# Decoder block: gated recurrence, state-space branch, retention and top-two expert layer

A Trainium2 kernel in raw Bass, and a series of changes to it. Each change is traced through the code, then its result is given.

The kernel runs a token sequence in eight chunks of 16 time steps. In each chunk the PE, the scalar engine and the vector engine advance a recurrence step by step, and between the steps they fuse, normalize, project and mix tokens of the previous chunk and of the current chunk's first half through PSUM banks 4 to 7 (`FB`, `QB`, `TB`, `SC`). After the last chunk the vector engine computes the routing, gpsimd scatters token rows to `xin`, eight experts run over two sets of weight buffers, and gpsimd gathers the results for the final normalization. Every engine has its own program, and named semaphores with counted thresholds are what orders them, both for SBUF buffers and for the shared PSUM banks.

## The inputs

The reference program's inputs, by name, type and shape:

~~~text
x: float32 [16, 128, 256]
ctx_1024: float32 [16, 128, 256]
L0_attn_A: float32 [64, 64]
L0_attn_Bw: float32 [64, 256]
L0_attn_Bb: float32 [64]
L0_attn_Cw: float32 [256, 64]
L0_attn_Cb: float32 [256]
L0_attn_Dw: float32 [256, 256]
L0_attn_Db: float32 [256]
L0_attn_W_ih: float32 [384, 256]
L0_attn_b_ih: float32 [384]
L0_attn_W_hh: float32 [384, 128]
L0_attn_b_hh: float32 [384]
L0_attn_proj_w: float32 [256, 128]
L0_attn_proj_b: float32 [256]
L0_attn_gate_w: float32 [2, 256]
L0_attn_gate_b: float32 [2]
L0_xattn_Wq: float32 [256, 256]
L0_xattn_Wk: float32 [256, 256]
L0_xattn_Wv: float32 [256, 256]
L0_ffn_gate_w: float32 [256, 8]
L0_ffn_gate_b: float32 [8]
L0_ffn_w1: float32 [8, 256, 1024]
L0_ffn_b1: float32 [8, 1024]
L0_ffn_w2: float32 [8, 1024, 256]
L0_ffn_b2: float32 [8, 256]
~~~

## The kernel

This version passes the check below. Parts that the changes do not touch are left out, as marked.

~~~python
from contextlib import ExitStack
import concourse.bass as bass
from concourse import mybir
F32 = mybir.dt.float32
U32 = mybir.dt.uint32
ALU = mybir.AluOpType
ACT = mybir.ActivationFunctionType
AX = mybir.AxisListType
B, N, D = 16, 128, 256
SSM, RNN = 64, 128
FF, E = 1024, 8
S = B * N
CAP = int(1.25 * S / E)
SLOTS = E * CAP
P = 128
ST = P // B
TILES = S // P
CH = 2 * ST
CHUNKS = N // CH
HD = D // P
FK = FF // P
EPS = 1e-5
NRM_STEPS = TILES
CC = {}
# ... lines 25 to 30 left out
CW = _at
def mk_decoder_kernel(nc, xtok, xT, ctxT, consts, AT, BwT, Bb, CwE, DwT, W_ihT, b_gates, W_hhT, projT,
                      proj_b, gateT, gate_b, WqT, WkT, WvT, rgwT, rgb, w1, b1, w2, b2, out):
    xin = nc.dram_tensor("xin", (SLOTS, D), F32, kind="Internal").ap()
    yout = nc.dram_tensor("yout", (SLOTS + 1, D), F32, kind="Internal").ap()
    with ExitStack() as ctx:
        def sb(name, shape, dt=F32):
            return ctx.enter_context(nc.sbuf_tensor(name, shape, dt))
        def sem(name):
            return ctx.enter_context(nc.semaphore(name))
        cst = sb("cst", [P, CW])
        def con(name):
            return cst[:, CC[name][0]:CC[name][1]]
# ... lines 44 to 123 left out
        RG = 4
# ... lines 125 to 132 left out
        bank = [ctx.enter_context(nc.psum_tensor(f"bank{i}", [P, 512], F32)) for i in range(8)]
        RZ = bank[0:2]
        NS = bank[2:4]
        FB = bank[4]
        QB = bank[5]
        TB = bank[6]
        SC = bank[7]
        NW = 2 * ST * B
        names = ("w_load k_load a_load c_load z_load e_load ctx_load0 ctx_load1 ctx_load2 ctx_load3 xin0 xin1 xfin0 xfin1 xres0 xres1 "
                 "init_v init_p kv_mm k_mul k_rot kv_copy gsum gcent "
                 "in_done rz_ready ns_ready r_ready sg_ready npre_ready n_ready zh_ready h_done hs_done "
                 "fin_ready gx_ready fuse_a fuse_b stat1 var1 eps1 rstd1 x1_ready x1tr_ready x1T_ready "
                 "q_ready qmul_ready qr_ready sc_ready ret_ready pv_ready res_ready back_ready "
                 "stat2 var2 eps2 rstd2 x2_ready rt ract rmm "
                 "scat xe0 xe1 w1l0 w1l1 w2l0 w2l1 xtr_ready xeT_ready h_mm h_even h_odd y_mm yT_ready ytr_ready yt_ready yst0 yst1 zrow "
                 "ga0 ga1 ga2 ga3 c_a c_b stat3 var3 eps3 rstd3 o_ready ost0 ost1 ost2 ost3 g_done")
        q = {n: sem(n) for n in names.split()}
        def ev(ap):
            return ap.rearrange("p (c two) -> p c two", two=2)[:, :, 0]
        def od(ap):
            return ap.rearrange("p (c two) -> p c two", two=2)[:, :, 1]
        def h_of(j, s):
            return od(hist[j][:, s * 2 * B:(s + 1) * 2 * B])
        def prev(j, s):
            return (j, s - 1) if s else (1 - j, ST - 1)
# ... lines 158 to 164 left out
        def _(sp):
            def load_in(k, j, first=False):
                if not first:
                    sp.wait_ge(q["in_done"], k - 1)
                sp.dma_start(xin_t[j][:], xT_d[:, :, bass.ts(k, P)]).then_inc(q[f"xin{j}"], 16)
            def load_fin(k, j, first=False):
                if not first:
                    sp.wait_ge(q["fuse_b"], k - 1)
                sp.dma_start(xfin_t[j][:], xT_d[:, :, bass.ts(k, P)]).then_inc(q[f"xfin{j}"], 16)
                sp.dma_start(xres[j][:], xtok[bass.ts(k, P), :]).then_inc(q[f"xres{j}"], 16)
            load_in(0, 0, True)
            sp.dma_start(wih[:], W_ihT.rearrange("(h p) r -> p h r", p=P)).then_inc(q["w_load"], 16)
# ... lines 177 to 182 left out
            sp.dma_start(dw[:], DwT.rearrange("(h p) r -> p h r", p=P)).then_inc(q["w_load"], 16)
            sp.dma_start(pw[:], projT).then_inc(q["w_load"], 16)
            sp.dma_start(pb[:], proj_b).then_inc(q["w_load"], 16)
            sp.dma_start(cwe[:], CwE).then_inc(q["w_load"], 16)
            sp.dma_start(gw[:], gateT.rearrange("(h p) r -> p h r", p=P)).then_inc(q["w_load"], 16)
            sp.dma_start(gb[:], gate_b.to_broadcast([P, 2])).then_inc(q["w_load"], 16)
            sp.dma_start(wq[:], WqT.rearrange("(h p) r -> p h r", p=P)).then_inc(q["w_load"], 16)
# ... lines 190 to 192 left out
            sp.dma_start(rgbt[:], rgb.to_broadcast([P, E])).then_inc(q["w_load"], 16)
            sp.dma_start(b1t[:], b1).then_inc(q["w_load"], 16)
            sp.dma_start(b2t[:], b2).then_inc(q["w_load"], 16)
            for e in range(2):
                sp.dma_start(w1t[e][:], w1_d[:, e]).then_inc(q[f"w1l{e}"], 16)
                sp.dma_start(w2t[e][:], w2_d[:, e]).then_inc(q[f"w2l{e}"], 16)
            with sp.Fori(0, CHUNKS - 1) as g:
# ... lines 200 to 202 left out
                load_fin(2 * g + 3, 1)
            sp.wait_ge(q["scat"], 16 * 2 * TILES)
            def load_xe(e, j):
                sp.dma_start(xe[j][:, 0:2, :], xin[bass.ds(e * CAP, 2 * P), :].rearrange("(c p) d -> p c d", p=P)).then_inc(q[f"xe{j}"], 16)
                sp.dma_start(xe[j][0:CAP - 2 * P, 2, :], xin[bass.ds(e * CAP + 2 * P, CAP - 2 * P), :]).then_inc(q[f"xe{j}"], 16)
            def store_y(e, j):
                sp.wait_ge(q["yt_ready"], e + 1)
                sp.dma_start(yout[bass.ds(e * CAP, 2 * P), :].rearrange("(c p) d -> p c d", p=P), yt[j][:, 0:2, :]).then_inc(q[f"yst{j}"], 16)
                sp.dma_start(yout[bass.ds(e * CAP + 2 * P, CAP - 2 * P), :], yt[j][0:CAP - 2 * P, 2, :]).then_inc(q[f"yst{j}"], 16)
            load_xe(0, 0)
            load_xe(1, 1)
            with sp.Fori(0, E // 2 - 1) as i:
                for j in range(2):
                    e = 2 * i + j
                    sp.wait_ge(q["xtr_ready"], e + 1)
                    load_xe(e + 2, j)
                    sp.wait_ge(q["h_mm"], FK * (e + 1))
                    sp.dma_start(w1t[j][:], w1_d[:, e + 2]).then_inc(q[f"w1l{j}"], 16)
                    sp.wait_ge(q["y_mm"], e + 1)
                    sp.dma_start(w2t[j][:], w2_d[:, e + 2]).then_inc(q[f"w2l{j}"], 16)
                    store_y(e, j)
            store_y(E - 2, 0)
            store_y(E - 1, 1)
            with sp.Fori(0, TILES // RG) as i:
                for r in range(RG):
                    sp.wait_ge(q["o_ready"], RG * i + (r + 1))
                    sp.dma_start(out[bass.ts(RG * i + r, P), :], ot[r][:]).then_inc(q[f"ost{r}"], 16)
            for r in range(RG):
                sp.wait_ge(q[f"ost{r}"], 16 * (TILES // RG))
        @block.gpsimd
        def _(pool):
            def rot_k(i):
                pool.wait_ge(q["k_mul"], 4 * (i + 1))
                pool.tensor_tensor(kT[:, 0, bass.ts(i, 512)], ktm[:, 0, :], ktm[:, 1, :], ALU.subtract).then_inc(q["k_rot"], 1)
                pool.tensor_tensor(kT[:, 1, bass.ts(i, 512)], ktm[:, 2, :], ktm[:, 3, :], ALU.add).then_inc(q["k_rot"], 1)
            def rstd(var, eps, out_, ready, done, scratch, n):
                pool.wait_ge(var, n)
                pool.tensor_tensor(scratch[0], scratch[1], epst[:, 0:scratch[0].shape[-1]], ALU.add).then_inc(eps, 1)
                pool.wait_ge(eps, n)
                pool.tensor_tensor(out_, scratch[0], mhalf[:, 0:scratch[0].shape[-1]], ALU.pow).then_inc(done, 1)
            def rstd_1(n):
                rstd(q["var1"], q["eps1"], rs1[:], None, q["rstd1"], (ve1[:], mv1[:, 1:2]), n + 1)
            def rot_q(c):
                pool.wait_ge(q["qmul_ready"], c + 1)
                pool.tensor_tensor(qr[:, 0, :], tm[:, 0, :], tm[:, 1, :], ALU.subtract).then_inc(q["qr_ready"], 1)
                pool.tensor_tensor(qr[:, 1, :], tm[:, 2, :], tm[:, 3, :], ALU.add).then_inc(q["qr_ready"], 1)
            def rstd_2(c):
                rstd(q["var2"], q["eps2"], rs2[:], None, q["rstd2"], (ve2[:], mv2[:, :, 1]), c + 1)
            def iteration(g, has_prev):
                if has_prev:
                    rstd_1(2 * g - 1)
                    rot_q(g - 1)
                rstd_1(2 * g)
                if has_prev:
                    rstd_2(g - 1)
            pool.memset(ones[:], 1.0).then_inc(q["init_p"], 1)
            pool.memset(mhalf[:], -0.5).then_inc(q["init_p"], 1)
            pool.memset(epst[:], EPS).then_inc(q["init_p"], 1)
            pool.wait_ge(q["init_v"], INIT_V)
            pool.wait_ge(q["init_p"], INIT_P)
            for i in range(SLOTS // P):
                pool.dma_start(xin[i * P:(i + 1) * P, :], c1[:]).then_inc(q["zrow"], 16)
            pool.dma_start(yout[SLOTS:SLOTS + 1, :], c1[0:1, :]).then_inc(q["zrow"], 16)
            for i in range(4):
                rot_k(i)
# ... lines 268 to 272 left out
            rstd_2(CHUNKS - 1)
            pool.wait_ge(q["zrow"], 16 * (SLOTS // P + 1))
            pool.wait_ge(q["rt"], RT_SLOT)
            for k in range(TILES):
                for j in range(2):
                    pool.indirect_dma_start(
                        xin[:, :], bass.IndirectOffsetOnAxis(ap=slu[:, j, k:k + 1], axis=0), x2[:, k, :], None,
                        bounds_check=SLOTS - 1, oob_is_err=False).then_inc(q["scat"], 16)
            for j in range(2):
                pool.wait_ge(q[f"yst{j}"], 32 * (E // 2))
            def gather(k):
                if k >= RG:
                    pool.wait_ge(q["c_b"], k - RG + 1)
                for j in range(2):
                    pool.indirect_dma_start(
                        yg[k % RG][j][:], None, yout[:, :], bass.IndirectOffsetOnAxis(ap=slu[:, j, k:k + 1], axis=0),
                        bounds_check=SLOTS, oob_is_err=False).then_inc(q[f"ga{k % RG}"], 16)
            def rstd_3(k):
                rstd(q["var3"], q["eps3"], rs3[k % 2][:], None, q["rstd3"], (ve3[:], mv3[k % 2][:, 1:2]), k + 1)
# ... lines 292 to 300 left out
        def _(act):
            def rec(g, j, s):
                t = CH * g + ST * j + s
                act.wait_ge(q["rz_ready"], t + 1)
                nc.scalar.activation(od(rzb[:]), RZ[j][:, s * 2 * B:(s + 1) * 2 * B], ACT.Sigmoid).then_inc(q["r_ready"], 1)
                act.wait_ge(q["npre_ready"], t + 1)
                nc.scalar.activation(od(nb[:]), od(ub[:]), ACT.Tanh).then_inc(q["n_ready"], 1)
                nc.scalar.activation(sgb[:], NS[j][0:SSM, NW + s * B:NW + (s + 1) * B], ACT.Sigmoid, bias=bb[:]).then_inc(q["sg_ready"], 1)
            def gates(n):
                act.wait_ge(q["fin_ready"], n + 1)
                for i in range(2):
                    nc.scalar.activation(gxs[:, i:i + 1], TB[:, i:i + 1], ACT.Sigmoid, bias=gb[:, i:i + 1]).then_inc(q["gx_ready"], 1)
            def x1T_copy(c):
                act.wait_ge(q["x1tr_ready"], c + 1)
                for h in range(HD):
                    nc.scalar.copy(x1T[:, h, :], TB[:, h * 256:(h + 1) * 256]).then_inc(q["x1T_ready"], 1)
            def iteration(g, has_prev):
                for s in range(CH):
                    rec(g, s // ST, s % ST)
                    if has_prev and s == 1:
                        gates(2 * g - 1)
                    if has_prev and s == 4:
                        x1T_copy(g - 1)
                    if s == 9:
                        gates(2 * g)
# ... lines 326 to 328 left out
            for i in range(4):
                act.dma_start(ctxb[:, :, bass.ts(i, 512)], ctxT_d[:, :, bass.ts(i, 512)]).then_inc(q[f"ctx_load{i}"], 16)
            act.wait_ge(q["w_load"], 16 * n_w)
            for b in range(B):
                act.wait_ge(q["kv_mm"], 4 + b + 1)
                nc.scalar.copy(vt[:, b, :], bank[4 + b % 4][:, 0:D]).then_inc(q["kv_copy"], 1)
            act.wait_ge(q["init_v"], INIT_V)
            iteration(0, False)
            with act.Fori(1, CHUNKS) as g:
# ... lines 338 to 341 left out
            nc.scalar.activation(pe_[:], pe_[:], ACT.Exp).then_inc(q["ract"], 1)
            def expert(i, j):
                e = 2 * i + j
                act.wait_ge(q["xtr_ready"], e + 1)
                for h in range(HD):
                    nc.scalar.copy(xeT[j][:, h, :], bank[h][:, 0:CAP]).then_inc(q["xeT_ready"], 1)
                for f in range(0, FK, 2):
                    act.wait_ge(q["h_mm"], FK * e + f + 1)
                    nc.scalar.activation(hT[:, f, :], bank[2 + f % 4][:, 0:CAP], ACT.Relu,
                                         bias=b1t[:, bass.ds(e * FK + f, 1)]).then_inc(q["h_even"], 1)
                act.wait_ge(q["y_mm"], e + 1)
                for h in range(HD):
                    nc.scalar.activation(yT[:, h, :], bank[6 + h][:, 0:CAP], ACT.Identity,
                                         bias=b2t[:, bass.ds(e * HD + h, 1)]).then_inc(q["yT_ready"], 1)
            with act.Fori(0, E // 2) as i:
                for j in range(2):
                    expert(i, j)
        @block.tensor
        def _(pe):
            def mm(out_, lhsT, rhs, start=True, stop=True):
                return nc.tensor.matmul(out_, lhsT, rhs, start=start, stop=stop, skip_group_check=True)
            def project_in(n, j):
                pe.wait_ge(q[f"xin{j}"], 16 * ((n - j) // 2 + 1) if isinstance(n, int) else 8 * n + (16 - 8 * j))
                mm(RZ[j][:, 0:NW], bg[:], con("bsel")[0:6, 0:NW], True, False)
                mm(NS[j][:, 0:NW], bg[:], con("bsel")[0:6, NW:2 * NW], True, False)
# ... lines 367 to 376 left out
            def rec(g, j, s):
                t = CH * g + ST * j + s
                pj, ps = prev(j, s)
                h = h_of(pj, ps)
                pe.wait_ge(q["h_done"], t + 1)
                mm(RZ[j][:, s * 32:s * 32 + 16], whh[:, 0:RNN], h, False, False)
                mm(RZ[j][:, s * 32 + 16:s * 32 + 32], whh[:, RNN:2 * RNN], h, False, False).then_inc(q["rz_ready"], 1)
                pe.wait_ge(q["hs_done"], t + 1)
                mm(ev(NS[j][:, s * 32:s * 32 + 32]), whh[:, 2 * RNN:3 * RNN], h, False, False)
                mm(NS[j][0:SSM, NW + s * B:NW + (s + 1) * B], at_w[:], hsb[pj][0:SSM, ps * B:(ps + 1) * B], False, False).then_inc(q["ns_ready"], 1)
            def fin_a(n, j):
                pe.wait_ge(q[f"xfin{j}"], 16 * ((n - j) // 2 + 1) if isinstance(n, int) else 8 * n + (16 - 8 * j))
                if not isinstance(n, int) or n >= 1:
                    pe.wait_ge(q["fuse_b"], n)
                mm(FB[:, 0:D], hsb[j][:], cwe[:], True, False)
                for h in range(HD):
                    mm(FB[:, 0:D], xfin_t[j][:, h, :], dw[:, h, :], False, h == 1)
            def fin_b(n, j):
                if j == 1:
                    pe.wait_ge(q["x2_ready"], n)
                mm(FB[:, D:2 * D], h_hist(j), pw[:], False, False)
                mm(FB[:, D:2 * D], ones[0:1, :], pb[:], False, True)
                for h in range(HD):
                    last = mm(TB[:, 0:2], xfin_t[j][:, h, :], gw[:, h, :], h == 0, h == 1)
                last.then_inc(q["fin_ready"], 1)
            def h_hist(j):
                return od(hist[j][:])
            def x1_tr(c):
                pe.wait_ge(q["x1_ready"], 2 * c + 2)
                pe.wait_ge(q["x2_ready"], 2 * c + 1)
                for j in range(2):
                    for h in range(HD):
                        last = nc.tensor.transpose(TB[:, h * 256 + j * P:h * 256 + (j + 1) * P], x1[j][:, h * P:(h + 1) * P], ident)
                last.then_inc(q["x1tr_ready"], 1)
            def q_proj(c):
                pe.wait_ge(q["x1T_ready"], 2 * c + 2)
                for o in range(HD):
                    for h in range(HD):
                        last = mm(QB[:, o * 256:(o + 1) * 256], wq[:, h, o * P:(o + 1) * P], x1T[:, h, :], h == 0, h == 1)
                last.then_inc(q["q_ready"], 1)
            def scores(c, r, n):
                if r == 0:
                    pe.wait_ge(q["qr_ready"], 2 * c + 2)
                for b in range(r, r + n):
                    for h in range(HD):
                        last = mm(SC[:, b * CH:(b + 1) * CH], kT[:, h, b * N:(b + 1) * N],
                                  qr[:, h, :].rearrange("p (t b) -> p t b", b=B)[:, :, b], h == 0, h == 1)
                if r + n == B:
                    last.then_inc(q["sc_ready"], 1)
            def mix(c, r, n):
                if r == 0:
                    pe.wait_ge(q["ret_ready"], c + 1)
                for b in range(r, r + n):
                    for h in range(HD):
                        last = mm(QB[:, h * 256:(h + 1) * 256].rearrange("p (t b) -> p t b", b=B)[:, :, b],
                                  vt[:, b, h * P:(h + 1) * P], ret[:, b, :])
                if r + n == B:
                    last.then_inc(q["pv_ready"], 1)
            def back(c, back_gates):
                pe.wait_ge(q["res_ready"], 2 * c + 2)
                pe.wait_ge(q["gx_ready"], back_gates)
                for j in range(2):
                    for h in range(HD):
                        nc.tensor.transpose(TB[:, j * 256 + h * P:j * 256 + (h + 1) * P], sT[:, h, j * P:(j + 1) * P], ident)
                for j in range(2):
                    for h in range(HD):
                        last = mm(SC[:, 264 + j * 8:272 + j * 8], sT[:, h, j * P:(j + 1) * P], rgc[:, h, :], h == 0, h == 1)
                last.then_inc(q["back_ready"], 1)
            def iteration(g, has_prev, has_next):
                for s in range(CH):
                    rec(g, s // ST, s % ST)
                    if has_prev:
                        if s == 0:
                            fin_a(2 * g - 1, 1)
                        if s == 1:
                            fin_b(2 * g - 1, 1)
                    if s == 2:
                        project_in(2 * g + 1, 1)
                    if has_prev:
                        if s == 4:
                            x1_tr(g - 1)
                        if s == 5:
                            q_proj(g - 1)
                        if s in (7, 8, 9, 10):
                            scores(g - 1, 4 * (s - 7), 4)
                    if s == 8:
                        fin_a(2 * g, 0)
                    if s == 9:
                        fin_b(2 * g, 0)
                    if has_next and s == 11:
                        project_in(2 * g + 2, 0)
                    if has_prev:
                        if s in (12, 13, 14, 15):
                            mix(g - 1, 4 * (s - 12), 4)
                if has_prev:
                    back(g - 1, 4 * g + 2)
            pe.wait_ge(q["w_load"], 16 * n_w)
            pe.wait_ge(q["init_p"], INIT_P)
            pe.wait_ge(q["init_v"], INIT_V)
            for h in range(HD):
                last = mm(bank[2][:, 0:E], ones[:], rgw[:, h, :], h == 0, h == 1)
            last.then_inc(q["gsum"], 1)
            pe.wait_ge(q["k_load"], 32)
            pe.wait_ge(q["c_load"], 16)
            for i in range(4):
# ... lines 482 to 502 left out
            c = CHUNKS - 1
            fin_a(TILES - 1, 1)
            fin_b(TILES - 1, 1)
            x1_tr(c)
            q_proj(c)
            scores(c, 0, 8)
            scores(c, 8, 8)
            mix(c, 0, 8)
            mix(c, 8, 8)
            back(c, 2 * TILES)
            pe.wait_ge(q["rt"], RT_CUM)
            flat = [x[:].rearrange("p e k -> p (e k)") for x in (pre, msk, suf)]
            for i, name in enumerate(("le", "diag", "lt")):
                last = mm(bank[0][:, 0:E * TILES], con(name), flat[i], i == 0, i == 2)
            last.then_inc(q["rmm"], 1)
            pe.wait_ge(q["rt"], RT_SLOT)
            def expert(i, j, first):
                e = 2 * i + j
                pe.wait_ge(q[f"xe{j}"], 32 * i + 32)
                if not first:
                    pe.wait_ge(q["xeT_ready"], 2 * e)
                for c3 in range(3):
                    m = min(P, CAP - c3 * P)
                    for h in range(HD):
                        last = nc.tensor.transpose(bank[h][:, c3 * P:c3 * P + m], xe[j][0:m, c3, h * P:(h + 1) * P], ident[0:m, 0:m])
                last.then_inc(q["xtr_ready"], 1)
                pe.wait_ge(q["xeT_ready"], 2 * e + 2)
                pe.wait_ge(q[f"w1l{j}"], 16 * i + 16)
                for f in range(FK):
                    if f >= 4:
                        pe.wait_ge(q["h_odd" if f % 2 else "h_even"], FK // 2 * e + (f - 4) // 2 + 1)
                    for h in range(HD):
                        last = mm(bank[2 + f % 4][:, 0:CAP], w1t[j][:, h, f * P:(f + 1) * P], xeT[j][:, h, :], h == 0, h == 1)
                    last.then_inc(q["h_mm"], 1)
                pe.wait_ge(q["h_even"], FK // 2 * (e + 1))
                pe.wait_ge(q["h_odd"], FK // 2 * (e + 1))
                pe.wait_ge(q[f"w2l{j}"], 16 * i + 16)
                if not first:
                    pe.wait_ge(q["yt_ready"], e)
                for h in range(HD):
                    for f in range(FK):
                        last = mm(bank[6 + h][:, 0:CAP], w2t[j][:, f, h * P:(h + 1) * P], hT[:, f, :], f == 0, f == FK - 1)
                last.then_inc(q["y_mm"], 1)
                pe.wait_ge(q["yT_ready"], 2 * e + 2)
                for c3 in range(3):
                    m = min(P, CAP - c3 * P)
                    for h in range(HD):
                        w = c3 * D + h * P
                        last = nc.tensor.transpose(bank[6 + w // 512][0:m, w % 512:w % 512 + P], yT[:, h, c3 * P:c3 * P + m], ident)
                last.then_inc(q["ytr_ready"], 1)
            expert(0, 0, True)
            expert(0, 1, False)
# ... lines 555 to 558 left out
        def _(dve):
            def rec(g, j, s):
# ... lines 561 to 564 left out
                nc.vector.tensor_tensor_scan(ub[:], rzb[:, 0:2 * B], NS[j][:, s * 32:s * 32 + 32], 0.0,
                                             ALU.mult, ALU.add).then_inc(q["npre_ready"], 1)
                nc.vector.tensor_scalar(ev(mb[:]), od(rzb[:, 2 * B:4 * B]), -1.0, 1.0, ALU.mult, ALU.add).then_inc(q["zh_ready"], 1)
                nc.vector.tensor_tensor(od(mb[:]), od(rzb[:, 2 * B:4 * B]), h_of(pj, ps), ALU.mult).then_inc(q["zh_ready"], 1)
                dve.wait_ge(q["zh_ready"], 2 * t + 2)
                dve.wait_ge(q["n_ready"], t + 1)
                nc.vector.tensor_tensor_scan(hist[j][:, s * 32:(s + 1) * 32], nb[:], mb[:], 0.0, ALU.mult, ALU.add).then_inc(q["h_done"], 1)
                dve.wait_ge(q["sg_ready"], t + 1)
                nc.vector.scalar_tensor_tensor(hsb[j][0:SSM, s * B:(s + 1) * B], NS[j][0:SSM, NW + s * B:NW + (s + 1) * B], bb[:], sgb[:],
                                               ALU.add, ALU.mult).then_inc(q["hs_done"], 1)
            def fuse(n, j, part):
                if part == 0:
                    dve.wait_ge(q["gx_ready"], 2 * n + 2)
                    dve.wait_ge(q[f"xres{j}"], 16 * ((n - j) // 2 + 1) if isinstance(n, int) else 8 * n + (16 - 8 * j))
                    nc.vector.scalar_tensor_tensor(s1a[:], FB[:, 0:D], gxs[:, 0:1], xres[j][:], ALU.mult, ALU.add).then_inc(q["fuse_a"], 1)
                else:
                    dve.wait_ge(q["fuse_a"], n + 1)
                    nc.vector.scalar_tensor_tensor(s1b[:], FB[:, D:2 * D], gxs[:, 1:2], s1a[:], ALU.mult, ALU.add).then_inc(q["fuse_b"], 1)
            def stats_1(n):
                dve.wait_ge(q["fuse_b"], n + 1)
                nc.vector.bn_stats(st1[:], s1b[:]).then_inc(q["stat1"], 1)
                dve.wait_ge(q["init_v"], INIT_V)
                dve.wait_ge(q["stat1"], n + 1)
                nc.vector.bn_aggr(mv1[:], st1[:]).then_inc(q["var1"], 1)
            def norm_1(n, j):
                dve.wait_ge(q["rstd1"], n + 1)
                nc.vector.tensor_scalar(x1[j][:], s1b[:], mv1[:, 0:1], rs1[:], ALU.subtract, ALU.mult).then_inc(q["x1_ready"], 1)
            def rotate(c):
                dve.wait_ge(q["q_ready"], c + 1)
                col = bass.ts(c, CH)
                cs = con("cosq")[:, col].unsqueeze(2).to_broadcast([P, CH, B])
                sn = con("sinq")[:, col].unsqueeze(2).to_broadcast([P, CH, B])
                for i, (half, tab) in enumerate(((0, cs), (1, sn), (1, cs), (0, sn))):
                    last = nc.vector.tensor_tensor(tm[:, i, :].rearrange("p (t b) -> p t b", b=B),
                                                   QB[:, half * 256:(half + 1) * 256].rearrange("p (t b) -> p t b", b=B), tab, ALU.mult)
                last.then_inc(q["qmul_ready"], 1)
            def decay(c):
                dve.wait_ge(q["sc_ready"], c + 1)
                m = con("mask")[:, bass.ts(c, CH)].unsqueeze(1).to_broadcast([P, B, CH])
                nc.vector.tensor_tensor(ret[:], SC[:, 0:B * CH].rearrange("p (b t) -> p b t", t=CH), m,
                                        ALU.mult).then_inc(q["ret_ready"], 1)
            def residual(c):
                dve.wait_ge(q["pv_ready"], c + 1)
                for h in range(HD):
                    nc.vector.tensor_tensor(sT[:, h, :], QB[:, h * 256:(h + 1) * 256], x1T[:, h, :], ALU.add).then_inc(q["res_ready"], 1)
            def stats_2(c):
                dve.wait_ge(q["back_ready"], c + 1)
                for j in range(2):
                    last = nc.vector.bn_stats(st2[:, j, :], TB[:, j * 256:(j + 1) * 256])
                last.then_inc(q["stat2"], 1)
                dve.wait_ge(q["init_v"], INIT_V)
                dve.wait_ge(q["stat2"], c + 1)
                for j in range(2):
                    last = nc.vector.bn_aggr(mv2[:, j, :], st2[:, j, :])
                last.then_inc(q["var2"], 1)
            def norm_2(c):
                dve.wait_ge(q["rstd2"], c + 1)
                for j in range(2):
                    nc.vector.scalar_tensor_tensor(lg[:, bass.ds(2 * c + j, 1), :].rearrange("p o e -> p (o e)"), SC[:, 264 + j * 8:272 + j * 8], rs2[:, j:j + 1],
                                                   rgbt[:], ALU.mult, ALU.add)
                    nc.vector.tensor_scalar(x2[:, bass.ds(2 * c + j, 1), :].rearrange("p o d -> p (o d)"), TB[:, j * 256:(j + 1) * 256], mv2[:, j, 0:1],
                                            rs2[:, j:j + 1], ALU.subtract, ALU.mult).then_inc(q["x2_ready"], 1)
            def iteration(g, has_prev):
                for s in range(CH):
                    rec(g, s // ST, s % ST)
                    if has_prev:
                        if s == 1:
                            fuse(2 * g - 1, 1, 0)
                        if s == 2:
                            fuse(2 * g - 1, 1, 1)
                            stats_1(2 * g - 1)
                        if s == 3:
                            norm_1(2 * g - 1, 1)
                        if s == 6:
                            rotate(g - 1)
                    if s == 9:
                        fuse(2 * g, 0, 0)
                    if s == 10:
                        fuse(2 * g, 0, 1)
                        stats_1(2 * g)
                    if s == 11:
                        norm_1(2 * g, 0)
                    if has_prev:
                        if s == 11:
                            decay(g - 1)
                if has_prev:
                    residual(g - 1)
                    stats_2(g - 1)
                    norm_2(g - 1)
            nc.vector.memset(rzb[:], 0.0).then_inc(q["init_v"], 1)
            nc.vector.memset(nb[:], 0.0).then_inc(q["init_v"], 1)
            nc.vector.memset(hist[1][:], 0.0).then_inc(q["init_v"], 1)
            nc.vector.memset(hsb[1][0:SSM, :], 0.0).then_inc(q["init_v"], 1)
            for j in range(2):
                nc.vector.memset(hsb[j][SSM:SSM + 2, :], 1.0).then_inc(q["init_v"], 1)
            nc.vector.memset(c1[:], 0.0).then_inc(q["init_v"], 1)
            dve.wait_ge(q["gsum"], 1)
            for h in range(HD):
# ... lines 663 to 671 left out
                for n, (half, tab) in enumerate(((0, cs), (1, sn), (1, cs), (0, sn))):
                    nc.vector.tensor_tensor(ktm[:, n, :].rearrange("p (b t) -> p b t", t=N),
                                            bank[4 + 2 * (i % 2) + half][:].rearrange("p (b t) -> p b t", t=N), tab,
                                            ALU.mult).then_inc(q["k_mul"], 1)
            dve.wait_ge(q["k_rot"], 8)
            dve.wait_ge(q["init_v"], INIT_V)
            dve.wait_ge(q["init_p"], INIT_P)
            nc.vector.memset(mb[:], 0.0).then_inc(q["h_done"], 1)
            nc.vector.memset(sgb[:], 0.0).then_inc(q["hs_done"], 1)
            nc.vector.memset(st2[:], 0.0).then_inc(q["x2_ready"], 1)
            iteration(0, False)
            with dve.Fori(1, CHUNKS) as g:
                iteration(g, True)
            n, c = TILES - 1, CHUNKS - 1
            fuse(n, 1, 0)
            fuse(n, 1, 1)
            stats_1(n)
            norm_1(n, 1)
            rotate(c)
            decay(c)
            residual(c)
            stats_2(c)
            norm_2(c)
            step = [0]
            def then(ins):
                step[0] += 1
                ins.then_inc(q["rt"], 1)
                dve.wait_ge(q["rt"], step[0])
            def bk(ap):
                return ap.unsqueeze(2).to_broadcast([P, TILES, E])
            dve.wait_ge(q["x2_ready"], TILES + 1)
            then(nc.vector.tensor_reduce(mx[:], lg[:], AX.X, ALU.max))
            then(nc.vector.tensor_tensor(pe_[:], lg[:], bk(mx[:]), ALU.subtract))
            dve.wait_ge(q["ract"], 1)
            then(nc.vector.tensor_reduce(mx[:], pe_[:], AX.X, ALU.add))
            then(nc.vector.reciprocal(mx[:], mx[:]))
            then(nc.vector.tensor_tensor(pe_[:], pe_[:], bk(mx[:]), ALU.mult))
            for k in range(TILES):
                last = nc.vector.max(top[:, k, :], pe_[:, k, :])
            then(last)
# ... lines 712 to 730 left out
            R = bank[0][:, 0:E * TILES].rearrange("p (e k) -> p e k", k=TILES)
# ... lines 732 to 737 left out
            for j in range(2):
                last = nc.vector.tensor_reduce(slf[:, j, :], oh[j][:].rearrange("p e k -> p k e"), AX.X, ALU.add)
            then(last)
            then(nc.vector.tensor_scalar(slu[:], slf[:], float(SLOTS), None, ALU.min))
            assert step[0] == RT_SLOT, step[0]
            def expert(i, j, first):
                e = 2 * i + j
                for f in range(1, FK, 2):
                    dve.wait_ge(q["h_mm"], FK * e + f + 1)
                    nc.vector.tensor_scalar(hT[:, f, :], bank[2 + f % 4][:, 0:CAP], b1t[:, bass.ds(e * FK + f, 1)], 0.0,
                                            ALU.add, ALU.max).then_inc(q["h_odd"], 1)
                dve.wait_ge(q["ytr_ready"], e + 1)
                if not first:
                    dve.wait_ge(q[f"yst{j}"], 32 * i)
                nc.vector.tensor_copy(yt[j][:, 0:2, :], bank[6][:].rearrange("p (c d) -> p c d", c=2))
                nc.vector.tensor_copy(yt[j][0:CAP - 2 * P, 2, :], bank[7][0:CAP - 2 * P, 0:D]).then_inc(q["yt_ready"], 1)
            expert(0, 0, True)
            expert(0, 1, True)
            with dve.Fori(1, E // 2) as i:
                for j in range(2):
                    expert(i, j, False)
            for k in range(TILES):
                r = k % RG
                dve.wait_ge(q[f"ga{r}"], 32 * (k // RG + 1))
                nc.vector.scalar_tensor_tensor(c1[:], yg[r][0][:], wt[:, 0, k:k + 1], x2[:, k, :], ALU.mult, ALU.add).then_inc(q["c_a"], 1)
                dve.wait_ge(q["c_a"], k + 1)
                nc.vector.scalar_tensor_tensor(c2[:], yg[r][1][:], wt[:, 1, k:k + 1], c1[:], ALU.mult, ALU.add).then_inc(q["c_b"], 1)
                dve.wait_ge(q["c_b"], k + 1)
                nc.vector.bn_stats(st3[:], c2[:]).then_inc(q["stat3"], 1)
                dve.wait_ge(q["stat3"], k + 1)
                nc.vector.bn_aggr(mv3[k % 2][:], st3[:]).then_inc(q["var3"], 1)
# ... lines 769 to 772 left out
INIT_V, INIT_P = 7, 3
RT_CUM = 12
RT_SLOT = 20
def _constants():
# ... lines 777 to 779 left out
    def put(name, a):
        c[:a.shape[0], CC[name][0]:CC[name][1]] = a
# ... lines 782 to 798 left out
    put("slot0", np.tile(np.repeat(np.arange(E) * CAP - 1.0, TILES), (P, 1)))
    put("keep", np.tile(np.tile((np.arange(TILES) > 0).astype(f), E), (P, 1)))
    put("iota", np.tile(np.arange(E, dtype=f), (P, 1)))
# ... lines 802 to 808 left out
def kernel(**inputs):
# ... lines 810 to 844 left out
    for name, v in arrays.items():
        v = np.ascontiguousarray(v)
        feeds[f"in_{name}"] = v
        args.append(nc.dram_tensor(f"in_{name}", v.shape, mybir.dt.from_np(v.dtype), kind="ExternalInput").ap())
    args.append(nc.dram_tensor("out_tok", (S, D), F32, kind="ExternalOutput").ap())
# ... lines 850 to 854 left out
~~~

## The check

Each version is built for the chip and then run in the instruction-level simulator with its race detector on. The run must end, and the outputs must be finite and agree with the reference within bounds. A version can fail by a data race (a PSUM bank conflict among them), a semaphore race, a deadlock, NaN or inf, wrong values, a read of memory that it has not written, or a refusal by the build. The simulator fills memory that was never written with NaN and refuses most reads of bytes that still belong to an earlier tile.

## Change 1, to the kernel above

~~~diff
--- before.py
+++ after.py
@@ -392,8 +392,8 @@
                 for h in range(HD):
                     mm(FB[:, 0:D], xfin_t[j][:, h, :], dw[:, h, :], False, h == 1)
             def fin_b(n, j):
-                if j == 1:
-                    pe.wait_ge(q["x2_ready"], n)
+                if j == 1 and (not isinstance(n, int) or n > 1):
+                    pe.wait_ge(q["x2_ready"], n - 1)
                 mm(FB[:, D:2 * D], h_hist(j), pw[:], False, False)
                 mm(FB[:, D:2 * D], ones[0:1, :], pb[:], False, True)
                 for h in range(HD):
@@ -403,7 +403,8 @@
                 return od(hist[j][:])
             def x1_tr(c):
                 pe.wait_ge(q["x1_ready"], 2 * c + 2)
-                pe.wait_ge(q["x2_ready"], 2 * c + 1)
+                if not isinstance(c, int) or c >= 1:
+                    pe.wait_ge(q["x2_ready"], 2 * c)
                 for j in range(2):
                     for h in range(HD):
                         last = nc.tensor.transpose(TB[:, h * 256 + j * P:h * 256 + (j + 1) * P], x1[j][:, h * P:(h + 1) * P], ident)
@@ -678,7 +679,6 @@
             dve.wait_ge(q["init_p"], INIT_P)
             nc.vector.memset(mb[:], 0.0).then_inc(q["h_done"], 1)
             nc.vector.memset(sgb[:], 0.0).then_inc(q["hs_done"], 1)
-            nc.vector.memset(st2[:], 0.0).then_inc(q["x2_ready"], 1)
             iteration(0, False)
             with dve.Fori(1, CHUNKS) as g:
                 iteration(g, True)
@@ -699,7 +699,7 @@
                 dve.wait_ge(q["rt"], step[0])
             def bk(ap):
                 return ap.unsqueeze(2).to_broadcast([P, TILES, E])
-            dve.wait_ge(q["x2_ready"], TILES + 1)
+            dve.wait_ge(q["x2_ready"], TILES)
             then(nc.vector.tensor_reduce(mx[:], lg[:], AX.X, ALU.max))
             then(nc.vector.tensor_tensor(pe_[:], lg[:], bk(mx[:]), ALU.subtract))
             dve.wait_ge(q["ract"], 1)
~~~

The change deletes the `st2` memset that gave `x2_ready` its initial count and lowers by one the `x2_ready` thresholds in `fin_b`, `x1_tr` and the routing, with guards against constant waits for zero. Two things are to be checked: whether each new threshold still orders `norm_2`'s reads of `TB` before the PE overwrites it, and whether `bn_stats` writes every element of `st2` that `bn_aggr` reads.

`norm_2` increments `x2_ready` twice, so without the memset the count after chunk `c` is `2 * c + 2`. In iteration `g`, `fin_b(2 * g - 1, 1)` waits for `n - 1`, which is 2g - 2, and `x1_tr(g - 1)` waits for `2 * c`, the same number. `norm_2(g - 2)` brings the count exactly there. At `g` = 1 the threshold is zero and no `norm_2` has run. After the loop `fin_b(TILES - 1, 1)` waits for 14, and chunks 0 to 6 give 14, so both `TB` reads of `norm_2(6)` are over. The routing wait for 16 needs all eight chunks. Each threshold orders the reads before the overwrite.

`stats_2` passes `st2[:, j, :]` to `bn_stats` as the output for `j` = 0 and 1, and `bn_aggr` reads the same two slices behind the wait for `stat2`. The Trainium skill states on its page about DVE write accounting that an instruction writes exactly the elements its destination pattern promises. Both slices are therefore filled in every chunk before they are read, and the memset's zeros reached no reader.

Verdict: it passes the check.

Result: the version passed the check.

## Change 2, on top of change 1

~~~diff
--- before.py
+++ after.py
@@ -699,7 +699,7 @@
                 dve.wait_ge(q["rt"], step[0])
             def bk(ap):
                 return ap.unsqueeze(2).to_broadcast([P, TILES, E])
-            dve.wait_ge(q["x2_ready"], TILES)
+            dve.wait_ge(q["x2_ready"], TILES + 1)
             then(nc.vector.tensor_reduce(mx[:], lg[:], AX.X, ALU.max))
             then(nc.vector.tensor_tensor(pe_[:], lg[:], bk(mx[:]), ALU.subtract))
             dve.wait_ge(q["ract"], 1)
~~~

The change raises the `x2_ready` threshold that the vector engine awaits before the first routing reduction from `TILES` to `TILES + 1`. Two things are to be checked: whether the increments of `x2_ready` over the whole kernel add up to the awaited count, and whether the wait covers the last `norm_2` write of `lg` before `tensor_reduce` reads it.

In the version it starts from, `x2_ready` is incremented by the `x2` write in `norm_2`, whose loop over `j` runs twice. `iteration(0, False)` does not call `norm_2`, the seven trips of `dve.Fori(1, CHUNKS)` call it once each, and `norm_2(c)` after the loop is the eighth call. Eight calls give 16 increments. No memset adds to the count there, and the new wait asks for `TILES + 1`, which is 17.

The last write of `lg` stands in front of the last `x2` write, which makes the sixteenth increment, so a wait for 17 would lie behind it. All 16 increments precede the wait in the vector engine's own program, and the count stays at 16.

The `tensor_reduce` behind the wait would add the first count to `rt`, which therefore stays at 0. The PE stops at `RT_CUM`, 12, and gpsimd at `RT_SLOT`, 20. No scatter is issued, so the sync engine stops at 512 on `scat`. None of them adds to `x2_ready`, and the run cannot end.

Verdict: it deadlocks.

Result: the version deadlocked.

~~~text
DeadlockException: Deadlock detected!
simulate(): machine quiescent with 20 timeline(s) still parked — deadlock:
  The program has branches, so an instruction said to be still to come may never run.
  Core 0: DVE is stuck at I-2760 (TensorReduce, kernel.py:703): x2_ready (Sem157) is 16 and must be >= 17. Everything found on this core that adds to it has run; DVE I-2758 (TensorScalarPtr, kernel.py:626) is the last in program order.
  Core 0: ACT is stuck at I-899 (Activation, kernel.py:342): rt (Sem158) is 0 and must be >= 2. DVE I-2760 (TensorReduce, kernel.py:703) would add 1, but DVE is stuck at it; 19 more instructions would add to it.
[cut]
~~~

## Change 3, to the kernel above

~~~diff
--- before.py
+++ after.py
@@ -432,9 +432,8 @@
                                   vt[:, b, h * P:(h + 1) * P], ret[:, b, :])
                 if r + n == B:
                     last.then_inc(q["pv_ready"], 1)
-            def back(c, back_gates):
+            def back(c):
                 pe.wait_ge(q["res_ready"], 2 * c + 2)
-                pe.wait_ge(q["gx_ready"], back_gates)
                 for j in range(2):
                     for h in range(HD):
                         nc.tensor.transpose(TB[:, j * 256 + h * P:j * 256 + (h + 1) * P], sT[:, h, j * P:(j + 1) * P], ident)
@@ -469,7 +468,7 @@
                         if s in (12, 13, 14, 15):
                             mix(g - 1, 4 * (s - 12), 4)
                 if has_prev:
-                    back(g - 1, 4 * g + 2)
+                    back(g - 1)
             pe.wait_ge(q["w_load"], 16 * n_w)
             pe.wait_ge(q["init_p"], INIT_P)
             pe.wait_ge(q["init_v"], INIT_V)
@@ -509,7 +508,7 @@
             scores(c, 8, 8)
             mix(c, 0, 8)
             mix(c, 8, 8)
-            back(c, 2 * TILES)
+            back(c)
             pe.wait_ge(q["rt"], RT_CUM)
             flat = [x[:].rearrange("p e k -> p (e k)") for x in (pre, msk, suf)]
             for i, name in enumerate(("le", "diag", "lt")):
~~~

The change removes the `gx_ready` wait from `back`, together with the `back_gates` argument at both call sites, and leaves the `res_ready` wait. Two things are to be checked: whether `res_ready` at `2 * c + 2` implies that `gates` has finished reading `TB[:, 0:2]` before the transposes overwrite it, and whether the same implication holds for the last `back` after the loop.

`residual` increments `res_ready` twice per chunk, so `back(g - 1)` waits for 2g, which only the second increment of `residual(g - 1)` supplies. The vector engine runs that call at the end of its iteration `g`, behind `fuse(2 * g, 0, 0)` at `s == 9`. That `fuse` waits for `gx_ready` to reach `2 * n + 2`, which is 4g + 2. `gates` gives two counts per call, each on completion of the activation that reads `TB[:, i:i + 1]`, so 4g + 2 covers `gates(0)` to `gates(2 * g)`. The last gate matmuls before `back` are those of `fin_b(2 * g, 0)`, whose reader is `gates(2 * g)`. The removed wait named the same 4g + 2, and `res_ready` carries it.

After the loop, `back(c)` with `c` = 7 waits for 16 on `res_ready`. The vector program reaches `residual(c)` only after `fuse(n, 1, 0)` with `n` = 15, which waits for `gx_ready` at 32. That is the removed `2 * TILES`, two counts for each of 16 `gates` calls. The reads of `TB[:, 0:2]` are over before these transposes too.

Verdict: it passes the check.

Result: the version passed the check.

## Change 4, on top of change 1

~~~diff
--- before.py
+++ after.py
@@ -392,8 +392,8 @@
                 for h in range(HD):
                     mm(FB[:, 0:D], xfin_t[j][:, h, :], dw[:, h, :], False, h == 1)
             def fin_b(n, j):
-                if j == 1 and (not isinstance(n, int) or n > 1):
-                    pe.wait_ge(q["x2_ready"], n - 1)
+                if j == 1:
+                    pe.wait_ge(q["x2_ready"], n)
                 mm(FB[:, D:2 * D], h_hist(j), pw[:], False, False)
                 mm(FB[:, D:2 * D], ones[0:1, :], pb[:], False, True)
                 for h in range(HD):
~~~

The change restores in `fin_b` the wait for `x2_ready` to reach `n` whenever `j == 1`, while the other `x2_ready` thresholds stay as they are. Two things are to be checked: whether `x2_ready` can reach `n` without a `norm_2` that itself depends on this `fin_b`, and whether the awaited count covers the previous chunk's reads of `TB`.

Without the `st2` memset `x2_ready` starts at 0 and rises by two in each `norm_2`. On the PE the first `fin_b` with `j == 1` is `fin_b(1, 1)`, at `s == 1` of iteration 1, and it now waits for 1. The first `norm_2` is `norm_2(0)`, at the end of the vector engine's iteration 1.

The circle closes from there. The PE stands before the matmuls that raise `fin_ready` from 1 to 2. The scalar engine's `gates(1)` waits for `fin_ready` at 2, so `gx_ready` stays at the 2 that `gates(0)` gave. The vector engine's `fuse(1, 1, 0)`, at `s == 1`, waits for `gx_ready` at 4. `norm_2(0)` lies behind that wait, so `x2_ready` stays at 0 and the PE never moves.

As for coverage, the previous chunk's reads of `TB` in `norm_2(g - 2)` are complete at a count of 2g - 2. The wait for `n`, 2g - 1, asks for one increment more, which only `norm_2(g - 1)` of the same iteration could give.

Verdict: it deadlocks.

Result: the version deadlocked.

~~~text
DeadlockException: Deadlock detected!
simulate(): machine quiescent with 27 timeline(s) still parked — deadlock:
  core 0 I-112: parked on SemWait { wait: SyncWait { sync_type: semaphore, id: 137, ant_name: Some("fuse_b"), wait_mode: sem_ge_reg, wait_value: None, wait_reg: Some("SP_tmp_89") }, receive_overhead_ns: 0 }
  core 0 I-1281: parked on DeviceAcquire { device: Engine { engine: PE, component: WAIT_STAGE }, role: OTHER, parts: DeviceParts { mask: 65535, mode: 0 } }
  core 0 I-1281: parked on SemWait { wait: SyncWait { sync_type: semaphore, id: 157, ant_name: Some("x2_ready"), wait_mode: sem_ge_reg, wait_value: None, wait_reg: Some("PE_tmp_1261") }, receive_overhead_ns: 29 }
  core 0 I-1282: parked on DeviceAcquire { device: Engine { engine: PE, component: WAIT_STAGE }, role: OTHER, parts: DeviceParts { mask: 65535, mode: 0 } }
[cut]
~~~

## Change 5, on top of change 1

~~~diff
--- before.py
+++ after.py
@@ -144,7 +144,7 @@
                  "fin_ready gx_ready fuse_a fuse_b stat1 var1 eps1 rstd1 x1_ready x1tr_ready x1T_ready "
                  "q_ready qmul_ready qr_ready sc_ready ret_ready pv_ready res_ready back_ready "
                  "stat2 var2 eps2 rstd2 x2_ready rt ract rmm "
-                 "scat xe0 xe1 w1l0 w1l1 w2l0 w2l1 xtr_ready xeT_ready h_mm h_even h_odd y_mm yT_ready ytr_ready yt_ready yst0 yst1 zrow "
+                 "scat xe0 xe1 w1l0 w1l1 w2l0 w2l1 xtr_ready xeT_ready h_mm h_act y_mm yT_ready ytr_ready yt_ready yst0 yst1 zrow "
                  "ga0 ga1 ga2 ga3 c_a c_b stat3 var3 eps3 rstd3 o_ready ost0 ost1 ost2 ost3 g_done")
         q = {n: sem(n) for n in names.split()}
         def ev(ap):
@@ -348,7 +348,7 @@
                 for f in range(0, FK, 2):
                     act.wait_ge(q["h_mm"], FK * e + f + 1)
                     nc.scalar.activation(hT[:, f, :], bank[2 + f % 4][:, 0:CAP], ACT.Relu,
-                                         bias=b1t[:, bass.ds(e * FK + f, 1)]).then_inc(q["h_even"], 1)
+                                         bias=b1t[:, bass.ds(e * FK + f, 1)]).then_inc(q["h_act"], 1)
                 act.wait_ge(q["y_mm"], e + 1)
                 for h in range(HD):
                     nc.scalar.activation(yT[:, h, :], bank[6 + h][:, 0:CAP], ACT.Identity,
@@ -531,12 +531,11 @@
                 pe.wait_ge(q[f"w1l{j}"], 16 * i + 16)
                 for f in range(FK):
                     if f >= 4:
-                        pe.wait_ge(q["h_odd" if f % 2 else "h_even"], FK // 2 * e + (f - 4) // 2 + 1)
+                        pe.wait_ge(q["h_act"], FK * e + f - 3)
                     for h in range(HD):
                         last = mm(bank[2 + f % 4][:, 0:CAP], w1t[j][:, h, f * P:(f + 1) * P], xeT[j][:, h, :], h == 0, h == 1)
                     last.then_inc(q["h_mm"], 1)
-                pe.wait_ge(q["h_even"], FK // 2 * (e + 1))
-                pe.wait_ge(q["h_odd"], FK // 2 * (e + 1))
+                pe.wait_ge(q["h_act"], FK * (e + 1))
                 pe.wait_ge(q[f"w2l{j}"], 16 * i + 16)
                 if not first:
                     pe.wait_ge(q["yt_ready"], e)
@@ -744,8 +743,9 @@
                 e = 2 * i + j
                 for f in range(1, FK, 2):
                     dve.wait_ge(q["h_mm"], FK * e + f + 1)
+                    dve.wait_ge(q["h_act"], FK * e + f)
                     nc.vector.tensor_scalar(hT[:, f, :], bank[2 + f % 4][:, 0:CAP], b1t[:, bass.ds(e * FK + f, 1)], 0.0,
-                                            ALU.add, ALU.max).then_inc(q["h_odd"], 1)
+                                            ALU.add, ALU.max).then_inc(q["h_act"], 1)
                 dve.wait_ge(q["ytr_ready"], e + 1)
                 if not first:
                     dve.wait_ge(q[f"yst{j}"], 32 * i)
~~~

The change replaces `h_even` and `h_odd` with one semaphore, `h_act`, incremented by both engines, and adds a wait on it before each odd vector step. Two things are to be checked: whether `h_act` at `FK * e + f - 3` implies that the bank reused at step `f` has been read, and whether `h_act` at `FK * (e + 1)` implies that all of `hT` is written.

At expert 0, step `f` = 5 reuses `bank[2 + f % 4]`, which is bank 3. Its earlier contents come from step 1 and are read by the vector engine's `tensor_scalar` for `f` = 1. The PE's wait there is for `FK * e + f - 3`, 2. The scalar engine's steps 0 and 2 wait only for `h_mm` at 1 and 3, and the PE issues steps 0 to 3 without any `h_act` wait. The vector step 1 waits for `h_act` at 1, which puts it behind scalar step 0, but no line puts scalar step 2 behind vector step 1.

The count of 2 can thus come from scalar steps 0 and 2 while vector step 1 is still reading bank 3. The PE then overwrites that bank. The Trainium skill's PSUM page names a PE write against a vector read of one bank as a collision, so a chip is harmed too.

`FK * (e + 1)` is 8 for expert 0: four scalar and four vector increments. None of the next expert's can precede its `h_mm`, so all of `hT` is written there. The fault is the wait for 2, whose second increment has two possible sources.

Verdict: it fails with a semaphore race.

Result: the version failed with a semaphore race.

~~~text
SemaphoreRace: Activation (I-931) increments semaphore 171:h_act from 2 to 3 and is not ordered after PE (I-1881)'s wait for it >= 2, which can be met by DVE (I-2844) (incremented it to 2) and also by this update: on hardware the wait may pass after either.
~~~

## Change 6, on top of change 1

~~~diff
--- before.py
+++ after.py
@@ -611,11 +611,10 @@
             def stats_2(c):
                 dve.wait_ge(q["back_ready"], c + 1)
                 for j in range(2):
-                    last = nc.vector.bn_stats(st2[:, j, :], TB[:, j * 256:(j + 1) * 256])
-                last.then_inc(q["stat2"], 1)
-                dve.wait_ge(q["init_v"], INIT_V)
-                dve.wait_ge(q["stat2"], c + 1)
-                for j in range(2):
+                    nc.vector.bn_stats(st2[:, j, :], TB[:, j * 256:(j + 1) * 256]).then_inc(q["stat2"], 1)
+                for j in range(2):
+                    dve.wait_ge(q["init_v"], INIT_V)
+                    dve.wait_ge(q["stat2"], 2 * c + j + 1)
                     last = nc.vector.bn_aggr(mv2[:, j, :], st2[:, j, :])
                 last.then_inc(q["var2"], 1)
             def norm_2(c):
~~~

The change makes both `bn_stats` of `stats_2` increment `stat2` and gives each `bn_aggr` its own wait, at `2 * c + j + 1`. Two things are to be checked: whether each `stat2` threshold implies that the `st2[:, j, :]` about to be read is written, and whether the single `var2` increment still covers both halves of `mv2`.

Each call of `stats_2` now adds two counts to `stat2`, the first from `bn_stats` for `j` = 0 and the second from `j` = 1, so the count before call `c` is 2c. The waits ask for 2c + 1 and 2c + 2. The Trainium skill states on its PSUM page that the vector queue is strict FIFO and that an increment attached to an engine instruction fires on its completion. At 2c + 1 `st2[:, 0, :]` is written, and at 2c + 2 `st2[:, 1, :]` is written. The next call cannot overwrite `st2` early, because `norm_2` between them waits for `rstd2`, which gpsimd raises only after `var2`.

After the second loop `last` is the `bn_aggr` for `j` = 1, and it increments `var2` once per call. The `bn_aggr` for `j` = 0 stands ahead of it in the same FIFO queue, and the waits between them concern `init_v` and `stat2` alone. `rstd_2(c)` waits for `var2` at `c + 1` before it reads `mv2[:, :, 1]`, and `norm_2` reads `mv2[:, j, 0:1]` only behind `rstd2`. One increment covers both halves.

Verdict: it passes the check.

Result: the version passed the check.

## Change 7, on top of change 6

~~~diff
--- before.py
+++ after.py
@@ -144,7 +144,7 @@
                  "fin_ready gx_ready fuse_a fuse_b stat1 var1 eps1 rstd1 x1_ready x1tr_ready x1T_ready "
                  "q_ready qmul_ready qr_ready sc_ready ret_ready pv_ready res_ready back_ready "
                  "stat2 var2 eps2 rstd2 x2_ready rt ract rmm "
-                 "scat xe0 xe1 w1l0 w1l1 w2l0 w2l1 xtr_ready xeT_ready h_mm h_even h_odd y_mm yT_ready ytr_ready yt_ready yst0 yst1 zrow "
+                 "scat xe0 xe1 w1l0 w1l1 w2l0 w2l1 xtr_ready xeT_ready h_mm h_act y_mm yT_ready ytr_ready yt_ready yst0 yst1 zrow "
                  "ga0 ga1 ga2 ga3 c_a c_b stat3 var3 eps3 rstd3 o_ready ost0 ost1 ost2 ost3 g_done")
         q = {n: sem(n) for n in names.split()}
         def ev(ap):
@@ -348,7 +348,7 @@
                 for f in range(0, FK, 2):
                     act.wait_ge(q["h_mm"], FK * e + f + 1)
                     nc.scalar.activation(hT[:, f, :], bank[2 + f % 4][:, 0:CAP], ACT.Relu,
-                                         bias=b1t[:, bass.ds(e * FK + f, 1)]).then_inc(q["h_even"], 1)
+                                         bias=b1t[:, bass.ds(e * FK + f, 1)]).then_inc(q["h_act"], 1)
                 act.wait_ge(q["y_mm"], e + 1)
                 for h in range(HD):
                     nc.scalar.activation(yT[:, h, :], bank[6 + h][:, 0:CAP], ACT.Identity,
@@ -531,12 +531,11 @@
                 pe.wait_ge(q[f"w1l{j}"], 16 * i + 16)
                 for f in range(FK):
                     if f >= 4:
-                        pe.wait_ge(q["h_odd" if f % 2 else "h_even"], FK // 2 * e + (f - 4) // 2 + 1)
+                        pe.wait_ge(q["h_act"], FK * e + f - 3)
                     for h in range(HD):
                         last = mm(bank[2 + f % 4][:, 0:CAP], w1t[j][:, h, f * P:(f + 1) * P], xeT[j][:, h, :], h == 0, h == 1)
                     last.then_inc(q["h_mm"], 1)
-                pe.wait_ge(q["h_even"], FK // 2 * (e + 1))
-                pe.wait_ge(q["h_odd"], FK // 2 * (e + 1))
+                pe.wait_ge(q["h_act"], FK * (e + 1))
                 pe.wait_ge(q[f"w2l{j}"], 16 * i + 16)
                 if not first:
                     pe.wait_ge(q["yt_ready"], e)
@@ -743,8 +742,9 @@
                 e = 2 * i + j
                 for f in range(1, FK, 2):
                     dve.wait_ge(q["h_mm"], FK * e + f + 1)
+                    dve.wait_ge(q["h_act"], FK * e + f)
                     nc.vector.tensor_scalar(hT[:, f, :], bank[2 + f % 4][:, 0:CAP], b1t[:, bass.ds(e * FK + f, 1)], 0.0,
-                                            ALU.add, ALU.max).then_inc(q["h_odd"], 1)
+                                            ALU.add, ALU.max).then_inc(q["h_act"], 1)
                 dve.wait_ge(q["ytr_ready"], e + 1)
                 if not first:
                     dve.wait_ge(q[f"yst{j}"], 32 * i)
~~~

The change replaces `h_even` and `h_odd` with one semaphore, `h_act`, incremented by the scalar and vector engines, with an added wait before each odd vector step. Two things are to be checked: whether the vector engine's `h_act` wait fixes the order in which both engines' increments arrive, and whether `h_act` at `FK * e + f - 3` implies that the bank for step `f` is free.

The added line `dve.wait_ge(q["h_act"], FK * e + f)` makes vector step 1 of expert 0 wait for a count of 1, so it runs behind scalar step 0. The scalar loop has only `act.wait_ge(q["h_mm"], FK * e + f + 1)`. For its step 2 that is `h_mm` at 3, and the PE reaches 3 without looking at `h_act`, because it waits only `if f >= 4`. The order is fixed in one direction only: scalar step 2 may increment before or after vector step 1.

At `f` = 4 the PE waits for 1, which only scalar step 0 can give, and that step is the reader of `bank[2]`. At `f` = 5 the PE waits for 2 and reuses `bank[3]`, whose reader is vector step 1. The count reaches 2 through scalar step 0 and vector step 1, or through scalar steps 0 and 2.

In the second case vector step 1 may still be reading `bank[3]` when the PE writes it. The same PSUM bank is then used by two engines at once, which harms a chip as well. The wait for 2 does not identify the increment that it needs.

Verdict: it fails with a semaphore race.

Result: the version failed with a semaphore race.

~~~text
SemaphoreRace: Activation (I-931) increments semaphore 171:h_act from 2 to 3 and is not ordered after PE (I-1881)'s wait for it >= 2, which can be met by DVE (I-2850) (incremented it to 2) and also by this update: on hardware the wait may pass after either.
~~~
